# A change to a kernel

A Trainium2 kernel in raw Bass. Each change is traced through the code before it is run; then its result is given, and at the end why.

## The inputs

From the reference program:

~~~python
kernel_name = 'mk_macaron_d1_jaxref_r8_cd50b3'
~~~

The reference program's inputs, by name, type and shape:

~~~text
L0_attn_x: float32 [8, 512, 128]
L0_attn_time_mix_k: float32 [1, 1, 128]
L0_attn_time_mix_v: float32 [1, 1, 128]
L0_attn_time_mix_r: float32 [1, 1, 128]
L0_attn_time_decay: float32 [128]
L0_attn_time_first: float32 [128]
L0_attn_Wk: float32 [128, 128]
L0_attn_Wv: float32 [128, 128]
L0_attn_Wr: float32 [128, 128]
L0_attn_Wo: float32 [128, 128]
L0_ffn_gate_w: float32 [128, 8]
L0_ffn_w1: float32 [8, 128, 512]
L0_ffn_w3: float32 [8, 128, 512]
L0_ffn_w2: float32 [8, 512, 128]
~~~

## The kernel

This version passes the check below. Parts that the changes do not touch are left out, as marked.

~~~python
from collections import Counter, namedtuple
from contextlib import ExitStack
import concourse.bass as bass
from concourse import mybir
ALU = mybir.AluOpType
ACT = mybir.ActivationFunctionType
AX = mybir.AxisListType
F32 = mybir.dt.float32
F16 = mybir.dt.float16
BF16 = mybir.dt.bfloat16
I32 = mybir.dt.int32
U8 = mybir.dt.uint8
P = 128
B, S, D = 8, 512, 128
# ... lines 15 to 21 stand in the diff
RUNS = len(UNITS)
SET = tuple(r % R1 for r in range(RUNS))
SETS = max(SET) + 1
U0 = tuple(sum(UNITS[r // R1 * R1:r]) for r in range(RUNS))
UG = max(UNITS)
JG = UG * JU
T = 128
STEPS = tuple((u * S * TOPK + E * (T - 1)) // T for u in UNITS)
SINGLES = E + 1
PAIRS = tuple((n - SINGLES) // 2 for n in STEPS)
NQ = tuple(n + SINGLES for n in PAIRS)
ROWS = tuple(max(STEPS[g::R1]) * T for g in range(SETS))
START = tuple(sum(STEPS[:r]) for r in range(RUNS + 1))
# ... lines 35 to 37 left out
UPW, DNW = 4 * F // 2, FC * D
WORDS = UPW + DNW
EPS = 1e-5
WS = 64.0
# ... lines 42 to 48 left out
RING = 6
# ... lines 50 to 53 left out
MIX = [("combine", 0), ("mstats", 1), ("mrsqrt", 1), ("mnorm", 2), ("hi_m", 2), ("lo_m", 2), ("turn_m", 4),
       ("xT", 4), ("pk", 5), ("k", 5), ("pv", 5), ("v", 5), ("peak", 5), ("pr", 6), ("r", 6), ("gaps", 6),
       ("exps", 7), ("exps2", 7), ("sum_a", 8), ("sum_b", 9), ("weigh", 9), ("divide", 10), ("divide2", 11),
       ("att", 11), ("out", 13), ("add", 13)]
CHOOSE = [("pick", 0), ("pick2", 0), ("count", 2), ("place", 2), ("place2", 2), ("scatter", 2), ("tiles", 3),
          ("weights", 3)]
FINISH = [("combine", 0), ("write", 3)]
MIX_DONE = [step for step, _ in MIX].index("att") + 1
HOLDS = [("turn", "A", "xnT"), ("turn_m", "A", "xT"), ("pv", "A", "v"), ("out", "A", "add"), ("count", "A", "place2"),
# ... lines 63 to 71 stand in the diff
ROOM = {"dve": 2.1, "act": 1.8}
RATE = 1.6
EARLY = -1
LEAD = 2
Chain = namedtuple("Chain", "steps run unit start follows done")
def make_plan():
    chains = []
    def chain(steps, run, b, first, follows=()):
        chains.append(Chain(steps, run, b, first, list(follows), []))
# ... lines 81 to 86 left out
    for run in range(2, R1):
        route(run, [chain(NORM, run, b, 0) for b in range(UNITS[run])])
    for g in range(R1):
        for b in range(UNITS[g]):
            mixed[U0[g] + b] = gathered[g, b] = chain(MIX, g, b, 10 ** 6)
        for run in range(R1, RUNS):
            if U0[run] + UNITS[run] in range(U0[g] + 1, U0[g] + UNITS[g] + 1):
                route(run, [chain(NORM, run, b, 0, [mixed[U0[run] + b]]) for b in range(UNITS[run])])
    for run in range(R1, RUNS - 1):
# ... lines 96 to 110 stand in the diff
                for c in range(TOPK)]
        waiting.append((due, ready, name, run, b, many))
    held, load, room = {}, Counter(), 0
    left = {run: UNITS[run] * JU * TOPK for run in range(1, RUNS)}
    clock, tile, entered = -1, -1, -1
    while tile < TILES - 1 or any(len(c.done) < len(c.steps) for c in chains):
        clock += 1
        if tile < TILES - 1 and not any(tile + 1 > START[run] - LEAD and left[run] for run in left):
            tile += 1
        wanted = set()
        for eng in ROOM:
            load[eng] = max(0, load[eng] - ROOM[eng])
        for run in range(RUNS - 1):
# ... lines 124 to 129 left out
        while room >= 1 and any(w[1] <= clock for w in waiting):
            first = min(w for w in waiting if w[1] <= clock)
            _, _, name, run, b, many = first
# ... lines 133 to 135 left out
            if not many:
                waiting.remove(first)
# ... lines 138 to 140 left out
        for k, (steps, run, b, start, follows, done) in enumerate(chains):
            lane = [c for c in chains[:k] if c.steps is steps]
            while len(done) < len(steps):
                step, at = steps[len(done)]
                due = done[-1] + at - steps[len(done) - 1][1] if done else start
                takes = [what for name, what, _ in HOLDS if name == step]
                frees = [what for _, what, name in HOLDS if name == step]
                if (clock < due or any(len(c.done) <= len(done) for c in lane[-1:])
                        or any(len(c.done) < len(c.steps) or c.done[-1] >= clock for c in follows)):
                    break
                if wanted & set(takes):
                    break
                if any(held.get(what) is not None for what in takes if what not in frees):
                    wanted.update(takes)
                    break
# ... lines 156 to 162 stand in the diff
                for what in takes:
                    held[what] = k
                for eng in COST:
                    load[eng] += COST[eng].get(step, 0)
                done.append(clock)
                plan.append((tile, step, run, b))
                if step == "scatter":
                    ask(clock + 1, START[run] - 3, "scatter", run, 0)
    last = [(TILES, step, RUNS - 1, b) for step in ("gather", "combine", "write") for b in range(UNITS[-1])]
# ... lines 172 to 179 left out
    run = run_of(t)
# ... lines 181 to 184 left out
TILE_OF = [tile_of(t) for t in range(TILES)]
FIRST_STEP = [next(t for t in range(TILES) if TILE_OF[t][0] == q) for q in range(QSTART[RUNS])]
def last_step(q):
    return FIRST_STEP[q] + TILE_OF[FIRST_STEP[q]][2] - 1
def wait(eng, sem, value):
    if not isinstance(value, int) or value > 0:
        eng.wait_ge(sem, value)
def in_order(tile, step, before_tiles=None):
    for _, name, run, b in (p for p in PLAN if p[0] == EARLY):
        step(name, run, b)
    if before_tiles:
        before_tiles()
    for t in range(TILES):
        tile(t)
        for _, name, run, b in (p for p in PLAN if p[0] == t):
            step(name, run, b)
def last_steps(step):
    for _, name, run, b in (p for p in PLAN if p[0] == TILES):
        step(name, run, b)
def macaron_kernel(nc, x, channel_vecs, att_w, gate, w1, w3, w2, out):
    with ExitStack() as ctx:
        def sb(name, shape, dt=F32):
            return ctx.enter_context(nc.sbuf_tensor(name, shape, dt))
        def ps(name, shape, dt=F32):
            return ctx.enter_context(nc.psum_tensor(name, shape, dt))
        def sem(name):
            return ctx.enter_context(nc.semaphore(name))
        rows_in = [nc.dram_tensor(f"rows_in{g}", (ROWS[g], 2 * D), F16, kind="Internal").ap() for g in range(SETS)]
# ... lines 213 to 216 left out
        gate_w = sb("gate_w", [P, E])
        att_raw = sb("att_raw", [P, 4, D])
        qkv_f = sb("qkv_f", [P, 6, D])
        qkv_w = sb("qkv_w", [P, 6, 2, D], F16)
        vecs = sb("vecs", [P, 5])
# ... lines 222 to 226 left out
        upper = sb("upper", [P, P], BF16)
        ones16 = sb("ones16", [P, P], BF16)
        zrow = sb("zrow", [P, 2 * D], F16)
        e_desc = sb("e_desc", [P, JG, E])
        t_iota = sb("t_iota", [P, max(PAIRS + (SINGLES,)), E])
        stats = sb("stats", [P, JU, 6])
        mv = sb("mv", [P, B, JU, 2])
        var = sb("var", [P, B, JU])
        bits = sb("bits", [P, B, JU], I32)
        rstd = sb("rstd", [P, B, JU])
        shift = sb("shift", [P, B, JU])
        nwt = sb("nwt", [P, B, JU])
        xn = sb("xn", [P, XSLOTS, JU, D])
# ... lines 240 to 258 stand in the diff
        eid = sb("eid", [P, QSTART[RUNS]], I32)
        rin = sb("rin", [P, SLOTS, 2, 2 * D], F16)
        rT = sb("rT", [P, 2, 2, 2 * T], F16)
        sil = sb("sil", [P, 2, FC * T])
        h = sb("h", [P, RING, FC * T])
        yrow = sb("yrow", [P, YSLOTS, D])
        yg = sb("yg", [P, UG, TOPK, JU, D])
# ... lines 266 to 269 left out
        stage_w = shared[:].rearrange("p (a k f) -> p a k f", a=2, k=E)
        used = [0]
        def part(cols):
            used[0] += cols
            return shared[:, used[0] - cols:used[0]]
        pp, aa, bb = (part(S + 1) for _ in range(3))
        dd, mn, e1, kv, num, den, tm, att = (part(S) for _ in range(8))
        mxx, e2 = (part(2 * S).rearrange("p (a s) -> p a s", a=2) for _ in range(2))
        pa = [ps(f"pa{q}", [P, FC * T]) for q in range(2)]
        pb = [ps(f"pb{q}", [P, FC * T]) for q in range(2)]
        pT = ps("pT", [P, 2, 2 * T], F16)
        py = ps("py", [P, D])
# ... lines 282 to 292 stand in the diff
        s_qf = sem("qkv_folded")
        s_qhi = sem("qkv_hi_made")
        s_qlo = sem("qkv_lo_made")
        s_wexp = sem("decay_exp_made")
# ... lines 297 to 301 left out
        s_afull = sem("bankA_full")
        s_aread = sem("bankA_read")
        s_bfull = sem("bankB_full")
        s_bread = sem("bankB_read")
# ... lines 306 to 309 left out
        s_scat = [sem(f"scattered{g}") for g in range(SETS)]
# ... lines 311 to 327 left out
        up_w = ffn_w[:, :, 0:UPW].bitcast(F16).rearrange("p e (a f) -> p e a f", a=4)
        block = ctx.enter_context(nc.Block())
        A_STEPS = ("turn", "turn_m", "pv", "out", "count")
        B_STEPS = ("logits", "pk", "pr", "count")
        NORMS = ("norm", "mnorm")
# ... lines 333 to 339 left out
        @block.sync
        def _(sp):
            xv = x.rearrange("b (j p) d -> p (b j) d", p=P)
            ov = out.rearrange("b (j p) d -> p (b j) d", p=P)
# ... lines 344 to 370 stand in the diff
                if t == START[run]:
                    sp.wait_ge(s_scat[SET[run]], 16 * TOPK * JU * sum(UNITS[SET[run]:run + 1:R1]))
                wait(sp, s_turn, q - SLOTS + 1)
                at = (t - START[run]) * T
                sp.dma_start(rin[:, q % SLOTS, 0:n, :],
                             rows_in[SET[run]][at:at + n * T, :].rearrange("(n p) c -> p n c", p=P)
                             ).then_inc(s_rin[q % SLOTS], 16)
            def store(t):
                run = run_of(t)
                at = (t - START[run]) * T
                sp.wait_ge(s_yrow, t + 1)
                sp.dma_start(rows_out[SET[run]][at:at + T, :], yrow[:, t % YSLOTS, :]
                             ).then_inc(s_yst[t % YSLOTS], 16)
            def step(name, run, b):
                if name == "write":
                    u, js = units(run, b)
                    sp.wait_ge(s_comb, count(("combine",), ("combine", run, b)))
                    sp.dma_start(ov[:, js, :], xres[:, js, :]).then_inc(s_out, 16)
# ... lines 389 to 398 left out
            sp.wait_ge(s_out, 16 * B)
        @block.gpsimd
        def _(pool):
            pool.memset(ident[:], 0.0).then_inc(s_const, 1)
            pool.memset(upper[:], 0.0).then_inc(s_const, 1)
# ... lines 404 to 410 left out
            pool.iota(e_desc[:], [[0, JG], [-1, E]], E, 0, allow_small_or_imprecise_dtypes=True).then_inc(s_const, 1)
            pool.iota(t_iota[:], [[1, max(PAIRS + (SINGLES,))], [0, E]], 0, 0, allow_small_or_imprecise_dtypes=True).then_inc(s_const, 1)
            def scatter(run, b, j, c):
                g = SET[run]
                at = (U0[run] + b) * JU + j
# ... lines 416 to 423 stand in the diff
            def gather(run, b, j, c):
                at = (U0[run] + b) * JU + j
                if (b, j, c) == (0, 0, 0):
                    for k in range(YSLOTS):
                        pool.wait_ge(s_yst[k], 16 * len(range(k, START[run + 1], YSLOTS)))
                if (j, c) == (0, 0):
                    before = [p[1:] for p in PLAN if p[1] == "gather" and p[3] == b]
                    at_b = before.index(("gather", run, b))
                    if at_b:
                        pool.wait_ge(s_comb, count(("combine",), ("combine", before[at_b - 1][1], b)))
                pool.indirect_dma_start(
                    yg[:, b, c, j, :], None, rows_out[SET[run]][0:STEPS[run] * T, :],
                    bass.IndirectOffsetOnAxis(ap=slot[:, c, at:at + 1], axis=0)).then_inc(s_gat[b], 16)
            def every(run, units):
                return [(run, b, j, c) for b in units for j in range(JU) for c in range(TOPK)]
            for one in every(0, range(UNITS[0])):
                scatter(*one)
            for gate, name, *one in TRANSFERS:
                wait(pool, s_h, gate)
                if name == "scatter":
                    scatter(*one)
                else:
                    gather(*one)
            for one in every(RUNS - 1, range(UNITS[-1])):
# ... lines 448 to 459 stand in the diff
                n = TILE_OF[FIRST_STEP[q]][2] * T
                act.wait_ge(s_turn, q + 1)
                if q >= 2:
                    act.wait_ge(s_up3, last_step(q - 2) + 1)
                act.activation(rT[:, q % 2, :, 0:n], pT[:, :, 0:n], ACT.Copy).then_inc(s_rT, 1)
            def copy_y(t):
                act.wait_ge(s_y, t + 1)
                wait(act, s_yst[t % YSLOTS], 16 * (t // YSLOTS))
                act.activation(yrow[:, t % YSLOTS, :], py[:], ACT.Copy).then_inc(s_yrow, 1)
            def tile(t):
                if t + 1 < TILES and TILE_OF[t + 1][1] == 0:
                    copy_T(TILE_OF[t + 1][0])
                act.wait_ge(s_up1, t + 1)
                act.activation(sil[:, t % 2, :], pa[t % 2][:], ACT.Silu, scale=1.0 / WS).then_inc(s_sil, 1)
                if t >= SKEW:
                    copy_y(t - SKEW)
            def normalise(name, run, b):
                u, js = units(run, b)
                i, at = count(NORMS, (name, run, b)), xn_slot(name, run, b)
                scale = "mrsqrt" if name == "mnorm" else "rsqrt"
                act.wait_ge(s_rstd, count(RSQRTS, (scale, run, 0 if (scale, run < 2) == ("rsqrt", True) else b)))
                if i > XSLOTS:
                    order = [p[1:] for p in PLAN if p[1] in NORMS]
                    old, orun, ob = order[i - XSLOTS - 1]
                    act.wait_ge(s_lo, count(("lo", "lo_m"), ("lo" if old == "norm" else "lo_m", orun, ob)))
                    if old == "norm":
                        act.wait_ge(s_afull, count(A_STEPS, ("turn", orun, ob)))
                for j in range(JU):
                    ins = act.activation(xn[:, at, j, :], xres[:, js, :][:, j, :], ACT.Identity,
                                         bias=shift[:, u, j:j + 1], scale=rstd[:, u, j:j + 1])
                ins.then_inc(s_xn, 1)
# ... lines 491 to 496 stand in the diff
                    src = ("norm" if name == "hi" else "mnorm", run, b)
                    act.wait_ge(s_xn, count(NORMS, src))
                    act.activation(parts[:, js, 0:D], xn[:, xn_slot(*src), :, :], ACT.Copy).then_inc(s_hi, 1)
                if name == "xnT":
                    act.wait_ge(s_afull, count(A_STEPS, ("turn", run, b)))
                    wait(act, s_bfull, count(("xnT",), me) and last_logits(run, b))
                    act.activation(xnT[:], bkA[:], ACT.Copy).then_inc(s_aread, 1)
                if name == "keep":
                    act.wait_ge(s_bfull, count(B_STEPS, ("logits", run, b)))
                    wait(act, s_chosen, run)
                    act.activation(logit[:, b * JU:(b + 1) * JU, :],
                                   bkB[:, 0:JU * E].rearrange("p (j e) -> p j e", e=E), ACT.Copy).then_inc(s_bread, 1)
                if name == "count":
                    act.wait_ge(s_chosen, run + 1)
                    jg = JU * UNITS[run]
                    act.activation(ed[:, 0, 0:jg], ed[:, 1, 0:jg], ACT.Tanh, scale=0.5).then_inc(s_ed, 1)
                if name == "xT":
                    act.wait_ge(s_afull, count(A_STEPS, ("turn_m", run, b)))
                    act.activation(xT[:, u % 2, :, 2:S + 2], bkA[:].bitcast(F16).rearrange("p (h s) -> p h s", h=2),
                                   ACT.Copy).then_inc(s_aread, 1)
                if name == "k":
                    act.wait_ge(s_bfull, count(B_STEPS, ("pk", run, b)))
                    wait(act, s_att, count(("att",), ("att", run, b)) - 2)
                    act.activation(kk[:, u % 2, :], bkB[:], ACT.Copy, scale=1.0 / WS).then_inc(s_bread, 1)
                if name == "v":
                    act.wait_ge(s_afull, count(A_STEPS, ("pv", run, b)))
                    act.activation(vv[:, u % 2, :], bkA[:], ACT.Copy, scale=0.5 / WS).then_inc(s_aread, 1)
                if name == "r":
                    act.wait_ge(s_bfull, count(B_STEPS, ("pr", run, b)))
                    act.activation(tr[:, u % 2, :], bkB[:], ACT.Tanh, scale=0.5 / WS).then_inc(s_bread, 1)
# ... lines 527 to 529 left out
                    act.activation(e1, mn, ACT.Exp)
                if name == "exps2":
                    act.activation(e2[:], mxx[:], ACT.Exp, scale=-1.0).then_inc(s_exp, 1)
            def last_logits(run, b):
# ... lines 534 to 540 stand in the diff
        def _(dve):
            chained = [0]
            def link(ins):
                chained[0] += 1
                ins.then_inc(s_chain, 1)
                dve.wait_ge(s_chain, chained[0])
# ... lines 547 to 552 stand in the diff
            def statistics(run, b):
                u, js = units(run, b)
                for j in range(JU):
                    ins = dve.bn_stats(stats[:, j, :], xres[:, js, :][:, j, :])
                link(ins)
                for j in range(JU):
                    ins = dve.bn_aggr(mv[:, u, j, :], stats[:, j, :])
# ... lines 560 to 572 stand in the diff
                u, js = units(run, b)
                src = ("norm" if name == "lo" else "mnorm", run, b)
                dve.wait_ge(s_xn, count(NORMS, src))
                dve.wait_ge(s_hi, count(("hi", "hi_m"), (SPLITS[src[0]], run, b)))
                dve.tensor_tensor(parts[:, js, D:2 * D], xn[:, xn_slot(*src), :, :], parts[:, js, 0:D],
# ... lines 578 to 584 stand in the diff
                    dve.wait_ge(s_const, 7)
                    dve.wait_ge(s_bread, max(count(B_STEPS, ("logits", run, b)) for b in range(UNITS[run])))
                src = masked if c else lg
                link(dve.tensor_reduce(mx[c][:, 0:jg], src, AX.X, ALU.max))
                link(dve.tensor_tensor(first, src, per_token(mx[c]), ALU.is_equal))
                link(dve.tensor_tensor(first, first, e_desc[:, 0:jg, :], ALU.mult))
                link(dve.tensor_reduce(kx[:, 0:jg], first, AX.X, ALU.max))
                link(dve.tensor_tensor(picked, e_desc[:, 0:jg, :], per_token(kx), ALU.is_equal))
                if c == 0:
                    link(dve.scalar_tensor_tensor(masked, picked, -BIG, lg, ALU.mult, ALU.add))
# ... lines 595 to 652 stand in the diff
                                  ALU.mult).then_inc(s_eid, 1)
            def expert_weights(run):
                jg = JU * UNITS[run]
                js = slice(U0[run] * JU, U0[run] * JU + jg)
                dve.wait_ge(s_ed, run + 1)
# ... lines 658 to 666 stand in the diff
                dve.tensor_scalar(wfull[:], wfull[:], wdec[:, 0:1], None, ALU.add)
                for i in range(3):
# ... lines 669 to 682 stand in the diff
                                         ALU.mult, ALU.subtract).then_inc(s_qlo, 1)
            def tile(t):
                dve.wait_ge(s_sil, t + 1)
                dve.wait_ge(s_up3, t + 1)
                if t >= RING:
                    dve.wait_ge(s_y, last_step(TILE_OF[t - RING][0]) + 1)
                dve.tensor_tensor(h[:, t % RING, :], sil[:, t % 2, :], pb[t % 2][:], ALU.mult).then_inc(s_h, 1)
            def combine(run, b):
                u, js = units(run, b)
                runs = [p[2] for p in PLAN if p[1] == "gather" and p[3] == b]
                dve.wait_ge(s_gat[b], 16 * TOPK * JU * (runs.index(run) + 1))
                for c in range(TOPK):
                    for j in range(JU):
                        xj = xres[:, js, :][:, j, :]
                        ins = dve.scalar_tensor_tensor(xj, yg[:, b, c, j, :], wts[:, c, u * JU + j:u * JU + j + 1],
                                                       xj, ALU.mult, ALU.add)
                    if c == 0:
                        link(ins)
                ins.then_inc(s_comb, 1)
                dve.wait_ge(s_comb, count(("combine",), ("combine", run, b)))
# ... lines 703 to 708 stand in the diff
                    if name == "stats" and run < R1:
                        dve.wait_ge(s_x[run], 16)
                    statistics(run, b)
                if name in ("rsqrt", "mrsqrt"):
                    rsqrt(slice(u, u + (UNITS[run] if name == "rsqrt" and run < 2 else 1)))
                if name in ("lo", "lo_m"):
                    parts_lo(name, run, b)
                if name == "pick":
# ... lines 717 to 723 left out
                if name == "tiles":
# ... lines 725 to 727 left out
                if name == "peak":
                    dve.wait_ge(s_bread, count(B_STEPS, ("pk", run, b)))
                    link(dve.tensor_tensor_scan(pp[:, 1:], wfull[:], k, NEG, ALU.add, ALU.max))
                    link(dve.scalar_tensor_tensor(dd, pp[:, 0:S], vecs[:, 4:5], k, ALU.subtract, ALU.subtract))
                if name == "gaps":
# ... lines 733 to 735 left out
                    dve.tensor_scalar(mxx[:, 1, :], dd, wdec[:, 1:2], 0.0, ALU.add, ALU.max).then_inc(s_min, 1)
                if name == "sum_a":
                    dve.wait_ge(s_exp, count(("exps2",), ("exps2", run, b)))
                    dve.wait_ge(s_aread, count(A_STEPS, ("pv", run, b)))
# ... lines 740 to 744 left out
                if name == "weigh":
                    dve.tensor_tensor(num, num, aa[:, 0:S], ALU.add)
                    dve.tensor_tensor(den, bb[:, 0:S], e2[:, 0, :], ALU.add).then_inc(s_sums, 1)
                    dve.wait_ge(s_sums, count(("weigh",), ("weigh", run, b)))
                if name == "divide":
                    dve.wait_ge(s_bread, count(B_STEPS, ("pr", run, b)))
# ... lines 751 to 754 left out
                if name == "att":
                    link(dve.reciprocal(tm[:, 3 * S // 4:], den[:, 3 * S // 4:]))
                    dve.tensor_tensor(att, num, tm, ALU.mult).then_inc(s_att, 1)
                if name == "add":
                    u, js = units(run, b)
                    at = count(A_STEPS, ("out", run, b))
                    dve.wait_ge(s_afull, at)
# ... lines 762 to 768 stand in the diff
            pe.wait_ge(s_const, 7)
            weight_bytes = ffn_w[:].rearrange("p e w -> p (e w)").bitcast(U8)
            def turn_tile(q):
                pe.wait_ge(s_rin[q % SLOTS], 16 * (q // SLOTS + 1))
                wait(pe, s_rT, q)
                for n in range(TILE_OF[FIRST_STEP[q]][2]):
                    for part in range(2):
                        mm = pe.transpose(pT[:, part, n * T:(n + 1) * T],
                                          rin[:, q % SLOTS, n, part * D:(part + 1) * D], ident16[:])
                mm.then_inc(s_turn, 1)
            def up(t, bank, w):
                q, half, n = TILE_OF[t]
                cols = n * T
                for i in range(FC // n):
                    c = half * (FC // n) + i
                    for k, (wp, xp) in enumerate(((0, 0), (0, 1), (1, 0))):
                        at = 2 * ((w + wp) * F + c * P)
                        mm = pe.matmul(bank[:, i * cols:(i + 1) * cols],
# ... lines 787 to 789 left out
            def down(t):
                q, block, n = TILE_OF[t]
                cols, per = n * T, FC // n
                wait(pe, s_yrow, t)
                for c in range(FC):
                    w = weight_bytes[:, bass.ds(experts[q] * 4 + 4 * (UPW + c * D), 4 * D)].bitcast(F32)
                    at = c % per * cols + block * T
                    mm = pe.matmul(py[:], h[:, (FIRST_STEP[q] + c // per) % RING, at:at + T], w, start=(c == 0),
                                   stop=(c == FC - 1))
                mm.then_inc(s_y, 1)
            experts = {}
            def load_experts(run):
                pe.wait_ge(s_eid, run + 1)
                _, found = nc.values_load_multi_w_load_instructions(
# ... lines 804 to 808 left out
            def tile(t):
                q, half, _ = TILE_OF[t]
                if t in START:
                    load_experts(run_of(t))
                if half == 0:
                    pe.wait_ge(s_rT, q + 1)
                wait(pe, s_h, t - 1)
                up(t, pa[t % 2], 0).then_inc(s_up1, 1)
                if t + 1 < TILES and TILE_OF[t + 1][1] == 0:
                    turn_tile(TILE_OF[t + 1][0])
                up(t, pb[t % 2], 2).then_inc(s_up3, 1)
                if t >= SKEW:
                    down(t - SKEW)
            def bank_free(s_read, uses):
                wait(pe, s_read, uses - 1)
            def project(u, i, bank):
                n = 0
                for f, start in ((i, 2), (3 + i, 1)):
                    for wp, xp in ((0, 0), (0, 1), (1, 0)):
                        mm = pe.matmul(bank[:], qkv_w[:, f, wp, :], xT[:, u % 2, xp, start:start + S],
# ... lines 829 to 831 left out
            def step(name, run, b):
                u, js = units(run, b)
                me = (name, run, b)
                if name in A_STEPS:
                    bank_free(s_aread, count(A_STEPS, me))
                if name in B_STEPS:
                    bank_free(s_bread, count(B_STEPS, me))
                if name == "turn":
                    pe.wait_ge(s_xn, count(NORMS, ("norm", run, b)))
                    for j in range(JU):
# ... lines 842 to 848 stand in the diff
                                       start=True, stop=True)
# ... lines 850 to 859 stand in the diff
                    for part in range(2):
                        for j in range(JU):
                            mm = pe.transpose(a16[:, part * S + j * P:part * S + (j + 1) * P],
                                              parts[:, u * JU + j, part * D:(part + 1) * D], ident16[:])
                    mm.then_inc(s_afull, 1)
                if name == "pk":
                    pe.wait_ge(s_qlo, 1)
                    pe.wait_ge(s_aread, count(A_STEPS, ("turn_m", run, b)))
                    project(u, 0, bkB).then_inc(s_bfull, 1)
                if name == "pv":
                    project(u, 1, bkA).then_inc(s_afull, 1)
                if name == "pr":
                    project(u, 2, bkB).then_inc(s_bfull, 1)
                if name == "out":
                    pe.wait_ge(s_att, count(("att",), ("att", run, b)))
                    for j in range(JU):
                        mm = pe.matmul(bkA[:, j * P:(j + 1) * P], att[:, j * P:(j + 1) * P], att_raw[:, 3, :],
                                       start=True, stop=True)
                    mm.then_inc(s_afull, 1)
            def weights_in():
                turn_tile(0)
                pe.wait_ge(s_uplo, E)
# ... lines 882 to 910 left out
~~~

## The check

Each version is built for the chip and then run in the instruction-level simulator with its race detector on. The run must end, and the outputs must be finite and agree with the reference within bounds. A version can fail by a data race, a semaphore race, a deadlock, NaN or inf, wrong values, a read of memory that it has not written, or a refusal by the build. The simulator fills memory that was never written with NaN and refuses most reads of bytes that still belong to an earlier tile. The race detector takes semaphore waits and drains, with what follows from them, as order. Queue order serves between TensorE's matmuls and transposes, except in the row-tile case below; on another engine it does not order a compute instruction's write after an earlier compute instruction's read, whatever the distance. It also counts as data races, when nothing orders them, two engines on one PSUM bank and 32-partition quadrant, reads included; two matmuls from different row tiles of one tiling mode into one bank and quadrant; and two Pool instructions in which different Q7 cores both read or both write the same 16 partitions, the cores being counted from each operand's start partition. A wait on an engine's compute instruction covers its earlier compute instructions. Most reads of SBUF or PSUM bytes last written under another tensor's name are refused, padding included.

## Change 1, to the kernel above

~~~diff
--- before.py
+++ after.py
@@ -15,7 +15,7 @@
 E, F, TOPK = 8, 512, 2
 FC = F // P
 JU = S // P
-FIRST = (2, 2, 2, 2)
+FIRST = (1, 2, 3, 2)
 SECOND = (3, 3, 2)
 UNITS = FIRST + SECOND
 R1 = len(FIRST)
@@ -63,9 +63,9 @@
          ("logits", "B", "keep"), ("pk", "B", "k"), ("pr", "B", "r"), ("count", "B", "place"),
          ("norm", "xn", "lo"), ("mnorm", "xn", "lo_m"), ("xnT", "xnT", "keep"), ("pick", "routing", "weights"),
          ("peak", "gaps", "exps2"), ("exps", "exps", "weigh"), ("sum_a", "sums", "att")]
-COST = {"dve": {"combine": 2.8, "stats": 1.7, "mstats": 1.7, "rsqrt": 2.5, "mrsqrt": 2.5, "lo": 0.7, "lo_m": 0.7,
+COST = {"dve": {"combine": 2.8, "stats": 1.7, "mstats": 1.7, "rsqrt": 2.3, "mrsqrt": 2.3, "lo": 0.7, "lo_m": 0.7,
                 "peak": 2.0, "gaps": 1.4, "sum_a": 1.9, "sum_b": 1.9, "weigh": 1.4, "divide": 1.6, "divide2": 1.8,
-                "att": 1.6, "add": 0.7, "pick": 1.6, "pick2": 1.8, "place": 4.0, "place2": 2.4, "tiles": 1.1,
+                "att": 1.6, "add": 0.7, "pick": 1.6, "pick2": 1.8, "place": 2.5, "place2": 1.6, "tiles": 1.1,
                 "weights": 0.3},
         "act": {"norm": 1.9, "mnorm": 1.9, "hi": 0.6, "hi_m": 0.6, "xnT": 0.6, "keep": 0.2, "xT": 1.0, "k": 0.6,
                 "v": 0.6, "r": 0.6, "exps": 1.9, "exps2": 2.3, "count": 0.2}}
@@ -96,15 +96,20 @@
         for b in range(UNITS[run]):
             gathered[run, b] = chain(FINISH, run, b, 10 ** 6)
     plan, early, one = [], range(UNITS[0]), range(UNITS[1])
-    plan += [(EARLY, "stats", 0, b) for b in early] + [(EARLY, "rsqrt", 0, 0)]
+    for b in early:
+        plan += [(EARLY, "stats", 0, b)]
+    plan += [(EARLY, "split", 0, 0), (EARLY, "rsqrt", 0, 0)]
     plan += [(EARLY, step, 0, b) for b in early for step in ("norm", "hi")]
-    plan += [(EARLY, "stats", 1, b) for b in one]
-    plan += [(EARLY, step, 0, b) for b in early for step in ("lo", "turn", "xnT", "logits", "keep")]
-    plan += [(EARLY, "rsqrt", 1, 0)]
-    plan += [(EARLY, step, 0, 0) for step, _ in CHOOSE[:2]]
-    plan += [(EARLY, "norm", 1, b) for b in one]
-    plan += [(EARLY, step, 0, 0) for step, _ in CHOOSE[2:]]
-    plan += [(EARLY, step, 1, b) for b in one for step in ("hi", "lo")]
+    plan += [(EARLY, "split", 0, 1)]
+    plan += [(EARLY, "lo", 0, b) for b in early]
+    for b in early:
+        plan += [(EARLY, step, 0, b) for step in ("turn", "xnT", "logits")]
+        plan += [(EARLY, "split", 0, 2 + e) for e in range(2) if b == UNITS[0] - 1]
+        plan += [(EARLY, "keep", 0, b)]
+    plan += [(EARLY, step, 0, 0) for step, _ in CHOOSE]
+    plan += [(EARLY, "stats", 1, b) for b in one] + [(EARLY, "split", 0, 4), (EARLY, "rsqrt", 1, 0)]
+    plan += [(EARLY, "split", 0, e) for e in range(5, E)]
+    plan += [(EARLY, step, 1, b) for b in one for step in ("norm", "hi", "lo")]
     transfers, waiting = [], []
     def ask(ready, due, name, run, b):
         many = [(u, j, c) for u in ([b] if name == "gather" else range(UNITS[run])) for j in range(JU)
@@ -156,7 +161,7 @@
                 if (step == "xT" and any(c.done and len(c.done) < MIX_DONE for c in lane[:-1])
                         or step == "keep" and any(len(c.done) < 2 or c.done[1] >= clock for c in chains
                                                   if c.steps is CHOOSE and c.run < run)
-                        or any(step in COST[eng] and load[eng] >= ROOM[eng] for eng in COST)):
+                        or run != 1 and any(step in COST[eng] and load[eng] >= ROOM[eng] for eng in COST)):
                     break
                 for what in frees:
                     held[what] = None
@@ -240,19 +245,21 @@
         parts = sb("parts", [P, B * JU, 2 * D], F16)
         xnT = sb("xnT", [P, S])
         logit = sb("logit", [P, JG, E])
-        rt = [sb(f"rt{i}", [P, JG, E]) for i in range(3)]
-        pick = [sb(f"pick{i}", [P, JG, E]) for i in range(2)]
+        rt = [sb(f"rt{i}", [P, JG, E]) for i in range(2)]
+        picks = sb("picks", [P, TOPK, JG, E])
+        placed = sb("placed", [P, TOPK, JG, E])
         mx = [sb(f"mx{i}", [P, JG]) for i in range(2)]
         kx = sb("kx", [P, JG])
         chosen = sb("chosen", [P, JG, E], BF16)
-        cnt = sb("cnt", [P, E * JG])
-        run_s = sb("run_s", [P, E * JG])
-        one_s = sb("one_s", [P, E * JG])
-        ne = sb("ne", [P, 12, E])
+        one_s = sb("one_s", [P, E])
         nei = sb("nei", [P, 3, E], I32)
+        kp = sb("kp", [P, 2, E])
+        pc = sb("pc", [P, 1 + E])
+        sc = sb("sc", [P, 1 + E])
+        ne = sb("ne", [P, 5, E])
         tcmp = sb("tcmp", [P, max(NQ), E])
         teid = sb("teid", [P, max(NQ)])
-        slotf = sb("slotf", [P, 2, JG])
+        slotf = sb("slotf", [P, TOPK, JG])
         slot = sb("slot", [P, 2, B * JU], I32)
         wts = sb("wts", [P, 2, B * JU])
         ed = sb("ed", [P, 2, JG])
@@ -282,11 +289,14 @@
         bkA = ps("bkA", [P, S])
         bkB = ps("bkB", [P, S])
         s_x = [sem(f"x_in{g}") for g in range(R1)]
-        s_small = sem("small_in")
+        s_gate = sem("gate_in")
+        s_vecs = sem("vecs_in")
+        s_attw = sem("att_w_in")
         s_stage = [sem(f"stage_in{i}") for i in range(E)]
         s_w2 = sem("w2_in")
         s_zrow = sem("zrow_made")
         s_fill = [sem(f"rows_zeroed{g}") for g in range(SETS)]
+        s_rest = [sem(f"more_rows_zeroed{g}") for g in range(SETS)]
         s_const = sem("const_made")
         s_uphi = sem("up_hi_made")
         s_uplo = sem("up_lo_made")
@@ -344,27 +354,33 @@
             def load_x(g):
                 js = slice(U0[g] * JU, (U0[g] + UNITS[g]) * JU)
                 sp.dma_start(xres[:, js, :], xv[:, js, :]).then_inc(s_x[g], 16)
-            def fill(g):
-                sp.dma_start(rows_in[g].rearrange("(p r) c -> p r c", p=P),
-                             zrow[:, None, :].to_broadcast([P, ROWS[g] // P, 2 * D])).then_inc(s_fill[g], 16)
-            load_x(0)
-            sp.dma_start(gate_w[:], gate).then_inc(s_small, 16)
-            sp.dma_start(vecs[:], channel_vecs).then_inc(s_small, 16)
-            load_x(1)
-            sp.wait_ge(s_zrow, 1)
-            fill(0)
-            for e in range(E):
+            def fill(g, start, end, filled):
+                rows = rows_in[g][start:end, :].rearrange("(r p) c -> p r c", p=P)
+                sp.dma_start(rows, zrow[:, None, :].to_broadcast([P, (end - start) // P, 2 * D])).then_inc(filled[g], 16)
+            def stage(e):
                 for n, a in enumerate((w1, w3)):
                     sp.dma_start(stage_w[:, n, e, :], a[e, :, :]).then_inc(s_stage[e], 16)
-                if e == 1:
-                    sp.dma_start(att_raw[:], att_w).then_inc(s_small, 16)
+            load_x(0)
+            sp.dma_start(gate_w[:], gate).then_inc(s_gate, 16)
+            sp.dma_start(vecs[:], channel_vecs).then_inc(s_vecs, 16)
+            stage(0)
+            stage(1)
+            load_x(1)
+            for e in range(2, E):
+                stage(e)
+            sp.wait_ge(s_zrow, 1)
+            fill(0, 0, STEPS[0] * T, s_fill)
+            sp.dma_start(att_raw[:], att_w).then_inc(s_attw, 16)
             for e in range(E):
                 sp.dma_start(ffn_w[:, e, UPW:WORDS].rearrange("p (c d) -> p c d", d=D),
                              w2[e, :, :].rearrange("(c p) d -> p c d", p=P)).then_inc(s_w2, 16)
             for g in range(1, R1):
-                fill(g)
+                fill(g, 0, STEPS[g] * T, s_fill)
                 if g > 1:
                     load_x(g)
+            for g in range(SETS):
+                if ROWS[g] > STEPS[g] * T:
+                    fill(g, STEPS[g] * T, ROWS[g], s_rest)
             def load(q):
                 t = FIRST_STEP[q]
                 run, n = run_of(t), TILE_OF[t][2]
@@ -416,8 +432,9 @@
                 if (b, j, c) == (0, 0, 0):
                     pool.wait_ge(s_slots, run + 1)
                     pool.wait_ge(s_lo, max(count(("lo", "lo_m"), ("lo", run, i)) for i in range(UNITS[run])))
-                    if run < R1:
-                        pool.wait_ge(s_fill[g], 16)
+                    pool.wait_ge(s_fill[g], 16)
+                    if run >= R1 and ROWS[g] > STEPS[g] * T:
+                        pool.wait_ge(s_rest[g], 16)
                 pool.indirect_dma_start(
                     rows_in[g][:], bass.IndirectOffsetOnAxis(ap=slot[:, c, at:at + 1], axis=0),
                     parts[:, at, :], None).then_inc(s_scat[g], 16)
@@ -448,12 +465,12 @@
                 gather(*one)
         @block.scalar
         def _(act):
-            act.wait_ge(s_small, 16 * 3)
+            act.wait_ge(s_vecs, 16)
             act.activation(wdec[:, 0:1], vecs[:, 3:4], ACT.Exp).then_inc(s_wexp, 1)
-            def split_weights():
-                for e in range(E):
-                    act.wait_ge(s_stage[e], 32)
-                    act.activation(up_w[:, e, 0::2, :], stage_w[:, :, e, :], ACT.Copy, scale=WS).then_inc(s_uphi, 1)
+            def split(e):
+                act.wait_ge(s_stage[e], 32)
+                act.activation(up_w[:, e, 0::2, :], stage_w[:, :, e, :], ACT.Copy, scale=WS).then_inc(s_uphi, 1)
+            def split_mix():
                 act.wait_ge(s_qf, 1)
                 act.activation(qkv_w[:, :, 0, :], qkv_f[:], ACT.Copy, scale=WS).then_inc(s_qhi, 1)
             def copy_T(q):
@@ -491,6 +508,8 @@
             def step(name, run, b):
                 u, js = units(run, b)
                 me = (name, run, b)
+                if name == "split":
+                    split(b)
                 if name in NORMS:
                     normalise(name, run, b)
                 if name in ("hi", "hi_m"):
@@ -534,7 +553,7 @@
                 i = count(("logits",), ("logits", run, b))
                 order = [p[1:] for p in PLAN if p[1] == "logits"]
                 return count(B_STEPS, order[i - 2]) if i >= 2 else 0
-            in_order(tile, step, before_tiles=lambda: (split_weights(), copy_T(0)))
+            in_order(tile, step, before_tiles=lambda: (copy_T(0), split_mix()))
             for t in range(TILES - SKEW, TILES):
                 copy_y(t)
         @block.vector
@@ -547,6 +566,8 @@
             dve.memset(zrow[:], 0.0).then_inc(s_zrow, 1)
             dve.memset(ones16[:], 1.0)
             dve.memset(one_s[:], 1.0)
+            dve.memset(pc[:, 0:1], 0.0)
+            dve.memset(sc[:, 0:1], 0.0)
             dve.memset(wfull[:], 0.0)
             dve.memset(eid[:], 0)
             link(dve.memset(xT[:, :, :, 0:2], 0.0))
@@ -560,13 +581,17 @@
                 link(ins)
             def rsqrt(bs):
                 v, r, w = var[:, bs, :], rstd[:, bs, :], nwt[:, bs, :]
-                link(dve.tensor_scalar(v, mv[:, bs, :, 1], EPS, None, ALU.add))
+                third = 8.0 / 3.0
+                link(dve.tensor_scalar(v, mv[:, bs, :, 1], EPS, third * third, ALU.add, ALU.mult))
                 link(dve.tensor_scalar(bits[:, bs, :], v.bitcast(I32), 1, None, ALU.logical_shift_right))
                 link(dve.tensor_scalar(r.bitcast(I32), bits[:, bs, :], -1.0, float(MAGIC), ALU.mult, ALU.add))
-                for _ in range(3):
-                    link(dve.tensor_tensor(w, r, r, ALU.mult))
-                    link(dve.scalar_tensor_tensor(w, w, -0.5, v, ALU.mult, ALU.mult))
-                    link(dve.scalar_tensor_tensor(r, w, 1.5, r, ALU.add, ALU.mult))
+                link(dve.tensor_tensor(w, r, r, ALU.mult))
+                link(dve.tensor_tensor(w, w, v, ALU.mult))
+                link(dve.scalar_tensor_tensor(w, w, -10.0 / 3.0, w, ALU.add, ALU.mult))
+                link(dve.scalar_tensor_tensor(r, w, 5.0, r, ALU.add, ALU.mult))
+                link(dve.tensor_tensor(w, r, r, ALU.mult))
+                link(dve.scalar_tensor_tensor(w, w, -0.5 / (third * third), v, ALU.mult, ALU.mult))
+                link(dve.scalar_tensor_tensor(r, w, 1.5, r, ALU.add, ALU.mult))
                 dve.scalar_tensor_tensor(shift[:, bs, :], mv[:, bs, :, 0], -1.0, r, ALU.mult,
                                          ALU.mult).then_inc(s_rstd, 1)
             def parts_lo(name, run, b):
@@ -578,7 +603,7 @@
                                   ALU.subtract).then_inc(s_lo, 1)
             def pick_expert(run, c):
                 jg = JU * UNITS[run]
-                lg, masked, first, picked = logit[:, 0:jg, :], rt[0][:, 0:jg, :], rt[1][:, 0:jg, :], pick[c][:, 0:jg, :]
+                lg, masked, first, picked = logit[:, 0:jg, :], rt[0][:, 0:jg, :], rt[1][:, 0:jg, :], picks[:, c, 0:jg, :]
                 def per_token(v):
                     return v[:, 0:jg, None].to_broadcast([P, jg, E])
                 if c == 0:
@@ -595,58 +620,47 @@
                 else:
                     wait(dve, s_ed, run)
                     dve.tensor_tensor(ed[:, 1, 0:jg], mx[1][:, 0:jg], mx[0][:, 0:jg], ALU.subtract)
-                    dve.tensor_tensor(chosen[:, 0:jg, :], pick[0][:, 0:jg, :], pick[1][:, 0:jg, :],
+                    dve.tensor_tensor(chosen[:, 0:jg, :], picks[:, 0, 0:jg, :], picks[:, 1, 0:jg, :],
                                       ALU.add).then_inc(s_chosen, 1)
             def place(run):
-                jg = JU * UNITS[run]
-                cnt_f, run_f = cnt[:, 0:E * jg], run_s[:, 0:E * jg]
-                cnt_e, run_e = (v.rearrange("p (e j) -> p e j", e=E) for v in (cnt_f, run_f))
+                pairs, singles, low, base, more = (ne[:, i, :] for i in range(5))
                 dve.wait_ge(s_bfull, count(B_STEPS, ("count", run, 0)))
-                dve.tensor_copy(cnt_e, bkB[:, 0:jg * E].rearrange("p (j e) -> p e j", e=E)).then_inc(s_bread, 1)
+                dve.tensor_scalar(nei[:, 0, :], bkB[:, 0:E], float(T - 1), None, ALU.add).then_inc(s_bread, 1)
                 dve.wait_ge(s_bread, count(B_STEPS, ("count", run, 0)))
-                link(dve.tensor_tensor_scan(run_f, one_s[:, 0:E * jg], cnt_f, 0.0, ALU.mult, ALU.add))
-                link(dve.tensor_reduce(ne[:, 0, :], cnt_e, AX.X, ALU.add))
-                link(dve.tensor_scalar(nei[:, 0, :], ne[:, 0, :], float(T - 1), None, ALU.add))
                 dve.tensor_scalar(nei[:, 1, :], nei[:, 0, :], T.bit_length() - 1, None, ALU.logical_shift_right)
                 link(dve.tensor_scalar(nei[:, 2, :], nei[:, 0, :], T.bit_length(), None, ALU.logical_shift_right))
-                link(dve.tensor_copy(ne[:, 1:3, :], nei[:, 1:3, :]))
-                link(dve.tensor_tensor_scan(ne[:, 3, :], one_s[:, 0:E], ne[:, 2, :], 0.0, ALU.mult, ALU.add))
-                link(dve.tensor_tensor(ne[:, 4, :], ne[:, 3, :], ne[:, 2, :], ALU.subtract))
-                link(dve.tensor_scalar(ne[:, 3:5, :], ne[:, 3:5, :], float(PAIRS[run]), None, ALU.min))
-                link(dve.tensor_tensor(ne[:, 5, :], ne[:, 3, :], ne[:, 4, :], ALU.subtract))
-                link(dve.scalar_tensor_tensor(ne[:, 6, :], ne[:, 5, :], -2.0, ne[:, 1, :], ALU.mult, ALU.add))
-                link(dve.tensor_tensor_scan(ne[:, 7, :], one_s[:, 0:E], ne[:, 6, :], 0.0, ALU.mult, ALU.add))
-                link(dve.tensor_tensor(ne[:, 8, :], ne[:, 7, :], ne[:, 6, :], ALU.subtract))
-                link(dve.tensor_scalar(ne[:, 8, :], ne[:, 8, :], float(T), float(2 * T * PAIRS[run]), ALU.mult, ALU.add))
-                link(dve.scalar_tensor_tensor(ne[:, 9, :], ne[:, 5, :], -2.0 * T, ne[:, 8, :], ALU.mult, ALU.add))
-                dve.scalar_tensor_tensor(ne[:, 10, :], ne[:, 4, :], 2.0 * T, ne[:, 9, :], ALU.mult, ALU.subtract)
-                link(dve.tensor_tensor(ne[:, 11, :], run_e[:, :, jg - 1], ne[:, 0, :], ALU.subtract))
-                link(dve.tensor_tensor(ne[:, 11, :], ne[:, 9, :], ne[:, 11, :], ALU.subtract))
-                link(dve.tensor_tensor(run_f, run_f, cnt_f, ALU.subtract))
-                link(dve.tensor_tensor(run_e, run_e, ne[:, 11, :, None].to_broadcast([P, E, jg]), ALU.add))
+                link(dve.tensor_copy(kp[:], nei[:, 1:3, :]))
+                link(dve.tensor_tensor_scan(pc[:, 1:], one_s[:], kp[:, 1, :], 0.0, ALU.mult, ALU.add))
+                link(dve.tensor_scalar(pc[:], pc[:], float(PAIRS[run]), None, ALU.min))
+                link(dve.tensor_tensor(pairs, pc[:, 1:], pc[:, 0:E], ALU.subtract))
+                link(dve.scalar_tensor_tensor(singles, pairs, -2.0, kp[:, 0, :], ALU.mult, ALU.add))
+                link(dve.tensor_tensor_scan(sc[:, 1:], one_s[:], singles, 0.0, ALU.mult, ALU.add))
+                link(dve.tensor_scalar(low, sc[:, 0:E], float(T), float(2 * T * PAIRS[run]), ALU.mult, ALU.add))
+                link(dve.scalar_tensor_tensor(base, pairs, -2.0 * T, low, ALU.mult, ALU.add))
+                link(dve.scalar_tensor_tensor(more, pc[:, 0:E], 2.0 * T, base, ALU.mult, ALU.subtract))
             def place2(run):
                 jg = JU * UNITS[run]
                 js = slice(U0[run] * JU, U0[run] * JU + jg)
-                run_e = run_s[:, 0:E * jg].rearrange("p (e j) -> p e j", e=E)
+                at, inside, both = rt[0][:, 0:jg, :], rt[1][:, 0:jg, :], placed[:, :, 0:jg, :]
+                def each(i):
+                    return ne[:, i, None, :].to_broadcast([P, jg, E])
                 dve.wait_ge(s_afull, count(A_STEPS, ("count", run, 0)))
-                dve.tensor_tensor(rt[0][:, 0:jg, :], bkA[:, 0:jg * E].rearrange("p (j e) -> p j e", e=E),
-                                  run_e.rearrange("p e j -> p j e"), ALU.add).then_inc(s_aread, 1)
+                dve.tensor_tensor(at, bkA[:, 0:jg * E].rearrange("p (j e) -> p j e", e=E), each(3),
+                                  ALU.add).then_inc(s_aread, 1)
                 dve.wait_ge(s_aread, count(A_STEPS, ("count", run, 0)))
-                at, inside = rt[0][:, 0:jg, :], rt[1][:, 0:jg, :]
-                link(dve.tensor_tensor(inside, at, ne[:, 8, None, :].to_broadcast([P, jg, E]), ALU.is_lt))
-                link(dve.tensor_tensor(inside, inside, ne[:, 10, None, :].to_broadcast([P, jg, E]), ALU.mult))
+                link(dve.tensor_tensor(inside, at, each(2), ALU.is_lt))
+                link(dve.tensor_tensor(inside, inside, each(4), ALU.mult))
                 link(dve.tensor_tensor(at, at, inside, ALU.add))
-                for c in range(TOPK):
-                    link(dve.tensor_tensor(rt[1 + c][:, 0:jg, :], rt[0][:, 0:jg, :], pick[c][:, 0:jg, :], ALU.mult))
-                for c in range(TOPK):
-                    link(dve.tensor_reduce(slotf[:, c, 0:jg], rt[1 + c][:, 0:jg, :], AX.X, ALU.add))
+                link(dve.tensor_tensor(both, picks[:, :, 0:jg, :], at[:, None, :, :].to_broadcast([P, TOPK, jg, E]),
+                                       ALU.mult))
+                link(dve.tensor_reduce(slotf[:, :, 0:jg], both, AX.X, ALU.add))
                 dve.tensor_copy(slot[:, :, js], slotf[:, :, 0:jg]).then_inc(s_slots, 1)
             def tiles(run):
                 np, nq = PAIRS[run], NQ[run]
-                dve.tensor_tensor(tcmp[:, 0:np, :], t_iota[:, 0:np, :], ne[:, 3, None, :].to_broadcast([P, np, E]),
+                dve.tensor_tensor(tcmp[:, 0:np, :], t_iota[:, 0:np, :], pc[:, None, 1:].to_broadcast([P, np, E]),
                                   ALU.is_ge)
                 link(dve.tensor_tensor(tcmp[:, np:nq, :], t_iota[:, 0:SINGLES, :],
-                                       ne[:, 7, None, :].to_broadcast([P, SINGLES, E]), ALU.is_ge))
+                                       sc[:, None, 1:].to_broadcast([P, SINGLES, E]), ALU.is_ge))
                 te = teid[:, 0:nq]
                 link(dve.tensor_reduce(te, tcmp[:, 0:nq, :], AX.X, ALU.add))
                 dve.tensor_scalar(eid[:, QSTART[run]:QSTART[run + 1]], te, float(E - 1), float(WORDS), ALU.min,
@@ -658,9 +672,15 @@
                 half = 0.25 / WS
                 dve.tensor_scalar(wts[:, 0, js], ed[:, 0, 0:jg], -half, half, ALU.mult, ALU.add)
                 dve.tensor_scalar(wts[:, 1, js], ed[:, 0, 0:jg], half, half, ALU.mult, ALU.add)
+            def split(e):
+                dve.wait_ge(s_uphi, e + 1)
+                dve.scalar_tensor_tensor(up_w[:, e, 1::2, :], stage_w[:, :, e, :], WS, up_w[:, e, 0::2, :],
+                                         ALU.mult, ALU.subtract).then_inc(s_uplo, 1)
             def weights():
-                dve.wait_ge(s_small, 16 * 3)
+                dve.wait_ge(s_attw, 16)
+                dve.wait_ge(s_vecs, 16)
                 dve.wait_ge(s_wexp, 1)
+                dve.wait_ge(s_uplo, E)
                 dve.tensor_scalar(omix[:], vecs[:, 0:3], -1.0, 1.0, ALU.mult, ALU.add)
                 link(dve.tensor_scalar(wdec[:, 0:1], wdec[:, 0:1], -1.0, None, ALU.mult))
                 dve.tensor_tensor(wdec[:, 1:2], wdec[:, 0:1], vecs[:, 4:5], ALU.add)
@@ -669,14 +689,10 @@
                     dve.tensor_scalar(qkv_f[:, i, :], att_raw[:, i, :], vecs[:, i:i + 1], None, ALU.mult)
                     ins = dve.tensor_scalar(qkv_f[:, 3 + i, :], att_raw[:, i, :], omix[:, i:i + 1], None, ALU.mult)
                 ins.then_inc(s_qf, 1)
-                for e in range(E):
-                    dve.wait_ge(s_uphi, e + 1)
-                    dve.scalar_tensor_tensor(up_w[:, e, 1::2, :], stage_w[:, :, e, :], WS, up_w[:, e, 0::2, :],
-                                             ALU.mult, ALU.subtract).then_inc(s_uplo, 1)
-                dve.wait_ge(s_uplo, E)
                 dve.memset(pp[:, 0:1], NEG)
                 dve.memset(aa[:, 0:1], 0.0)
                 link(dve.memset(bb[:, 0:1], 0.0))
+            def split_mix():
                 dve.wait_ge(s_qf, 1)
                 dve.wait_ge(s_qhi, 1)
                 dve.scalar_tensor_tensor(qkv_w[:, :, 1, :], qkv_f[:], WS, qkv_w[:, :, 0, :],
@@ -703,6 +719,8 @@
             def step(name, run, b):
                 u, _ = units(run, b)
                 k, v, r = kk[:, u % 2, :], vv[:, u % 2, :], tr[:, u % 2, :]
+                if name == "split":
+                    split(b)
                 if name == "combine":
                     combine(run, b)
                 if name in ("stats", "mstats"):
@@ -762,7 +780,11 @@
                     dve.tensor_tensor(xres[:, js, :], xres[:, js, :], bkA[:].rearrange("p (j d) -> p j d", d=D),
                                       ALU.add).then_inc(s_aread, 1)
                     dve.wait_ge(s_aread, at)
-            in_order(tile, step, before_tiles=weights)
+            def tile_and_mix(t):
+                tile(t)
+                if t == 1:
+                    split_mix()
+            in_order(tile_and_mix, step, before_tiles=weights)
             last_steps(step)
         @block.tensor
         def _(pe):
@@ -842,7 +864,7 @@
                         mm = pe.transpose(bkA[:, j * P:(j + 1) * P], xn[:, xn_slot("norm", run, b), j, :], ident[:])
                     mm.then_inc(s_afull, 1)
                 if name == "logits":
-                    pe.wait_ge(s_small, 16 * 3)
+                    pe.wait_ge(s_gate, 16)
                     pe.wait_ge(s_aread, count(A_STEPS, ("turn", run, b)))
                     for j in range(JU):
                         mm = pe.matmul(bkB[:, j * E:(j + 1) * E], xnT[:, j * P:(j + 1) * P], gate_w[:],
@@ -850,10 +872,17 @@
                     mm.then_inc(s_bfull, 1)
                 if name == "count":
                     pe.wait_ge(s_chosen, run + 1)
-                    cols = UNITS[run] * JU * E
-                    cv = chosen[:].rearrange("p j e -> p (j e)")[:, 0:cols]
-                    pe.matmul(bkB[:, 0:cols], ones16[:], cv, start=True, stop=True).then_inc(s_bfull, 1)
-                    pe.matmul(bkA[:, 0:cols], upper[:], cv, start=True, stop=True).then_inc(s_afull, 1)
+                    jg = UNITS[run] * JU
+                    flat = chosen[:].rearrange("p j e -> p (j e)")
+                    for j in range(jg):
+                        mm = pe.matmul(bkB[:, 0:E], ones16[:], flat[:, j * E:(j + 1) * E], start=(j == 0),
+                                       stop=(j == jg - 1))
+                    mm.then_inc(s_bfull, 1)
+                    pe.matmul(bkA[:, 0:jg * E], upper[:], flat[:, 0:jg * E], start=True, stop=False)
+                    for j in range(1, jg):
+                        mm = pe.matmul(bkA[:, j * E:jg * E], ones16[:], flat[:, 0:(jg - j) * E], start=False,
+                                       stop=(j == jg - 1))
+                    mm.then_inc(s_afull, 1)
                 if name == "turn_m":
                     pe.wait_ge(s_lo, count(("lo", "lo_m"), ("lo_m", run, b)))
                     a16 = bkA[:].bitcast(F16)
~~~

### Trace

Step 1, inventory.
- `FIRST` becomes (1,2,3,2); `STEPS`, `PAIRS`, `ROWS`, `U0` and `START` move with it.
- `COST` numbers change, and run 1 is exempted from the load test in the planner.
- The early plan is rebuilt, with "split" entries.
- Buffers: `rt` goes from 3 to 2, `pick` becomes `picks`, and `placed`, `kp`, `pc`, `sc` are new. `cnt` and `run_s` go; `one_s` and `ne` shrink.
- Semaphores: `s_small` splits into `s_gate`, `s_vecs`, `s_attw`; `s_rest` is new.
- SP: load order changes, and `fill` covers row ranges. Pool: the scatter waits change.
- ACT and DVE: `split` per expert, `split_mix` moved. DVE: rsqrt, `place`, `place2`, `tiles`.
- PE: `count` is now accumulated in `bkB[:, 0:E]` and `bkA`.

Step 2, sizes. STEPS = (1024u+1016)//128 gives 15, 23, 31 for u = 1, 2, 3. PAIRS are 3, 7, 11, and 2·3+9 = 15 agrees. UNITS is (1,2,3,2,3,3,2), with UG = 3 and JG = 12 as before. The sum of PAIRS over the first four runs is 28 both ways. ROWS in tiles: set 0 max(15,31)=31; set 1 max(23,31)=31; set 2 max(31,23)=31; set 3 23. SBUF: `placed` adds 768 bytes, while one `rt`, `cnt` and `run_s` remove 384 each, so space does not grow.

Step 3, does each later run still get a home? U0 is 0,1,3,6 and then 0,3,6. Run 4 ends at unit 3, in range(2,4) for g=1. Run 5 ends at 6, in range(4,7) for g=2. Run 6 ends at 8, in range(7,9) for g=3. Each is routed once. Run 4 reuses set 0 only after mixing units 0 to 2, which needs run 0's gathers and hence its stores and loads. Runs 5 and 6 reuse sets 1 and 2 after mixing runs 2 and 3. The reuse order stands.

Step 4, row filling. `fill(0, 0, STEPS[0] * T, s_fill)` zeroes 1920 rows; rows 1920 to 3968 come later under `s_rest[0]`. Does run 0 touch those later rows? Its loads end at row 15·128. Its scatter names `rows_in[g][:]` but its slots lie below STEPS·T, so by address it is disjoint from the second fill. Would the declared whole-tensor destination count? The eight scatters of run 0 already share that destination with no wait between them, and the same held in the version that passed; the writes of two DMAs on one queue are not ordered, so a whole-tensor reading would have flagged them. Some doubt stays. Run 4 waits `s_rest[0]` and run 5 `s_rest[1]`. Sets 2 and 3 have ROWS equal to STEPS·T, so nothing is filled and nothing waited for.

Step 5, split semaphores. `gate_w` is read in "logits" after `pe.wait_ge(s_gate, 16)`. `vecs` is waited for by ACT and by DVE's `weights`. PE reads `att_raw[:, 3, :]` in "out" without a wait of its own; it waits `s_att`, which DVE raises after `dve.wait_ge(s_attw, 16)`. The order follows through DVE.

Step 6, can the early plan lock? ACT: split 0, norm, hi, split 1, xnT, splits 2 and 3, keep, tanh, splits 4 to 7 and run 1's norm and hi. DVE: stats, split 0 (needs `s_uphi` 1), rsqrt, split 1, lo, splits 2 and 3, picks, place. PE: turn, logits, count. ACT's norm needs rsqrt, which needs only ACT's split 0, already issued. DVE's split 2 needs ACT to pass xnT, which needs PE's turn, which needs norm. No cycle. Both sides walk experts 0 to 7 in order, so `s_uphi` e+1 means expert e. The printed SP lines block only on `s_zrow`, DVE's early memset. XSLOTS is set in lines left out.

Step 7, before the tiles. ACT does `copy_T(0)` and then `split_mix`, which needs `s_qf`. PE does `turn_tile(0)` and then waits `s_uplo` E. DVE's `weights` raises `s_qf` without needing ACT's `copy_T`. `split_mix` on DVE comes after tile 1 and waits `s_qhi`, raised before ACT's tile 0. "pk" waits `s_qlo`, and the mix follows run 0's gathers, after tile 14. `pp`, `aa` and `bb` alias `stage_w`; their memsets follow `dve.wait_ge(s_uplo, E)`, and each split waited for ACT's read. `link(dve.memset(bb[:, 0:1], 0.0))` also covers the earlier `wfull` writes.

Step 8, PE "count". For jg=4, `bkB[:, 0:8]` sums four ones-products: start at j=0, stop at j=3. In `bkA` the start matmul covers 32 columns and sets their bits. Then j=1 adds chosen 0..2 to columns 8..31, j=2 adds 0..1 to 16..31, j=3 adds 0 to 24..31. Token block j thus gets all earlier blocks' counts. Per the Trainium skill's PSUM page, a matmul without the first flag adds where the bit is set, so the nested ranges accumulate. The groups are in separate banks, and DVE reads each after its own full semaphore, raised on the last matmul.

Step 9, `place`. The old sum was expert-wise prefix, minus earlier experts' totals, plus old `ne[9]`. The prefix now sits in `bkA`, so adding `base` = low − 2T·pairs suffices. `pc` column 0 is zero, so `pc[:, 0:E]` is the exclusive clamped sum, as old `ne[4]`; `sc` likewise. `each(2)`, `each(3)`, `each(4)` select low, base, more, matching old 8, 9, 10. The zero columns are memset ahead of a link. The PSUM-to-int32 write goes to SBUF with one PSUM input, and its completion is waited through `s_bread`. Each dependent operation is linked, including `tiles`' reads of `pc` and `sc` ahead of the next run's writes. The skill's VectorE pages warn that a same-engine read after write needs a semaphore, and here it has one.

Step 10, `place2` shapes. `both` is [P,2,jg,E], three free dimensions, and `at` repeats by a zero step. The reduce over E gives [P,2,jg], which fits `slotf`. All `rt` uses are linked or waited for through `s_aread`, and both products go to `placed`, so two suffice; `placed` is written before its reduce.

Step 11, rsqrt. v carries (8/3)². With w = r²v near 1, r·(w²−10w/3+5) is 8/3 of the cubic step, which removes the scale. A 3.4% seed error falls to about 1e-4, then to about 2e-8 by the Newton step with −0.5/(8/3)². The values agree.

Step 12, planner. Exempting run 1 only lets its steps be placed sooner. Tiles past `START[run] - LEAD` stall while `left[run]` is positive, so scatters still precede their tiles. The pool limit and some gates are in lines left out.

Step 13, weighing. No certain fault was found. The riskiest new access is the second fill of `rows_in[0]` beside run 0's scatter. It is closed by slots staying below STEPS·T, and for run 4 by `pool.wait_ge(s_rest[g], 16)`. The residual risks are a detector that takes the whole scatter destination, and a schedule lock through unseen XSLOTS or gates. The forecast is a pass.

Verdict before the run: it passes the check (chance of passing: 75 in 100).

### Result

The version passed the check. It also gave the right result on a Trainium2 chip.

## Why change 1 passed

A near version failed with a semaphore race:

~~~text
SemaphoreRace: Pool (I-724) waits for semaphore $117 rows_zeroed0 >= 16, which can be met by SP (I-73) (incremented it to 16) and also by SP (I-88) (incremented it to 32): on hardware the wait may pass after either.
~~~

From that version to this one:

~~~diff
--- before.py
+++ after.py
@@ -297,4 +297,5 @@
         s_zrow = sem("zrow_made")
         s_fill = [sem(f"rows_zeroed{g}") for g in range(SETS)]
+        s_rest = [sem(f"more_rows_zeroed{g}") for g in range(SETS)]
         s_const = sem("const_made")
         s_uphi = sem("up_hi_made")
@@ -354,7 +355,7 @@
                 js = slice(U0[g] * JU, (U0[g] + UNITS[g]) * JU)
                 sp.dma_start(xres[:, js, :], xv[:, js, :]).then_inc(s_x[g], 16)
-            def fill(g, start, end):
+            def fill(g, start, end, filled):
                 rows = rows_in[g][start:end, :].rearrange("(r p) c -> p r c", p=P)
-                sp.dma_start(rows, zrow[:, None, :].to_broadcast([P, (end - start) // P, 2 * D])).then_inc(s_fill[g], 16)
+                sp.dma_start(rows, zrow[:, None, :].to_broadcast([P, (end - start) // P, 2 * D])).then_inc(filled[g], 16)
             def stage(e):
                 for n, a in enumerate((w1, w3)):
@@ -369,5 +370,5 @@
                 stage(e)
             sp.wait_ge(s_zrow, 1)
-            fill(0, 0, STEPS[0] * T)
+            fill(0, 0, STEPS[0] * T, s_fill)
             sp.dma_start(att_raw[:], att_w).then_inc(s_attw, 16)
             for e in range(E):
@@ -375,10 +376,10 @@
                              w2[e, :, :].rearrange("(c p) d -> p c d", p=P)).then_inc(s_w2, 16)
             for g in range(1, R1):
-                fill(g, 0, STEPS[g] * T)
+                fill(g, 0, STEPS[g] * T, s_fill)
                 if g > 1:
                     load_x(g)
             for g in range(SETS):
                 if ROWS[g] > STEPS[g] * T:
-                    fill(g, STEPS[g] * T, ROWS[g])
+                    fill(g, STEPS[g] * T, ROWS[g], s_rest)
             def load(q):
                 t = FIRST_STEP[q]
@@ -432,5 +433,7 @@
                     pool.wait_ge(s_slots, run + 1)
                     pool.wait_ge(s_lo, max(count(("lo", "lo_m"), ("lo", run, i)) for i in range(UNITS[run])))
-                    pool.wait_ge(s_fill[g], 16 if run < R1 or ROWS[g] == STEPS[g] * T else 32)
+                    pool.wait_ge(s_fill[g], 16)
+                    if run >= R1 and ROWS[g] > STEPS[g] * T:
+                        pool.wait_ge(s_rest[g], 16)
                 pool.indirect_dma_start(
                     rows_in[g][:], bass.IndirectOffsetOnAxis(ap=slot[:, c, at:at + 1], axis=0),
~~~

The place most easily broken is the zero fill of `rows_in`, which this change issues as two DMAs for sets 0 and 1: ROWS of 31 tiles against STEPS of 15 and 23. Run 0 needs the first part landed before its scatters; run 4 needs both.

In the near version both parts incremented `s_fill[g]`, and run 0's scatter waited `s_fill[0]` for 16. The message names Pool I-724 waiting for `rows_zeroed0 >= 16`, and SP I-73 and I-88 raising it to 16 and 32. I-73 is likely `fill(0, 0, STEPS[0] * T)` and I-88 the later fill of set 0. SP waits for nothing of I-73's before issuing I-88.

The rule stands in the Trainium skill's DMA page, and the message flags its breach: a DMA's 16 comes from engines finishing independently, so two DMAs in flight on one semaphore can fill the count together. Run 0 could then scatter while part of its zeros was outstanding, and a late zero write could overwrite a row (not run).

Here `fill(g, STEPS[g] * T, ROWS[g], s_rest)` gives the second part its own semaphore. `pool.wait_ge(s_fill[g], 16)` then has one producer, and runs 4 and 5 add `pool.wait_ge(s_rest[g], 16)`. Run 0's rows, below 1920, are disjoint from the second fill.

The trace in hindsight. The forecast was right. Step 4 decided the rows: 1920 to 3968 filled later, waits on `s_rest`. It asked about overlapping data; why a wait for 16 on one semaphore cannot serve with both fills in flight was never asked, so the main risk was only half closed.

Step 6, "The printed SP lines block only on `s_zrow`", is false as written: `load` waits `s_scat` and `s_turn`, `store` waits `s_yrow`; it holds for the start-up loads and fills. Step 12, "only lets its steps be placed sooner", is false: run 1's steps still add to `load`, so other runs' load tests can delay them.

The pass settles step 4's whole-destination doubt for this checker and the schedule doubt of steps 6, 12 and 13, which rested partly on left-out lines.

To carry over. When a change splits one DMA into two that may be in flight together, check that they increment different semaphores, that every wait on a shared one counts both, or that the second is issued after a wait for the first; disjoint destination rows do not make a shared count safe.
